# A change to a kernel

A Trainium2 kernel in Tile. Each change is traced through the code before it is run; then its result is given, and at the end why.

## The inputs

From the reference program:

~~~python
kernel_name = 'mk_gnn_resnorm_d1_gnn_r8_42d599'
_drawn_inputs = setup_inputs
def setup_inputs(seed: int=0):
    np.random.seed(seed)
    _w = jnp.asarray
    def _rec_inputs():
        import jax
        import jax.numpy as jnp
        _gk = jax.random.key(seed)
        x = -0.000202 + 1 * jax.random.normal(jax.random.fold_in(_gk, 1), (6250, 128), jnp.float32)
        src = jax.random.randint(jax.random.fold_in(_gk, 2), (100000,), 0, 6250, jnp.int32)
        dst = jnp.minimum((6250 * jax.random.uniform(jax.random.fold_in(_gk, 3), (100000,)) ** 2.0).astype(jnp.int32), 49999)
        _o = jnp.argsort(dst, stable=True)
        src = src[_o]
        dst = dst[_o]
        return (x, src, dst)
    x, src, dst = _rec_inputs()
    def _L0_gnn_setup():
        import jax, jax.numpy as jnp
        import numpy as np
        N_NODES = 6250
        N_EDGES = 100000
        NODE_DIM = 128
        HIDDEN = 256
        def _glorot(key, shape):
            fan_in, fan_out = (shape[0], shape[1])
            lim = np.sqrt(6.0 / (fan_in + fan_out)).astype(np.float32)
            return jax.random.uniform(key, shape, jnp.float32, -lim, lim)
        key = jax.random.key(seed)
        ks = jax.random.split(key, 12)
        node_features = jax.random.normal(ks[0], (N_NODES, NODE_DIM), jnp.float32)
        edge_index = jax.random.randint(ks[1], (2, N_EDGES), 0, N_NODES, jnp.int64)
        return {'node_features': node_features, 'edge_index': edge_index, 'Wm1': _glorot(ks[2], (2 * NODE_DIM, HIDDEN)), 'bm1': jnp.zeros((HIDDEN,), jnp.float32), 'Wm2': _glorot(ks[3], (HIDDEN, HIDDEN)), 'bm2': jnp.zeros((HIDDEN,), jnp.float32), 'Wm3': _glorot(ks[4], (HIDDEN, NODE_DIM)), 'bm3': jnp.zeros((NODE_DIM,), jnp.float32), 'Wn1': _glorot(ks[5], (2 * NODE_DIM, HIDDEN)), 'bn1': jnp.zeros((HIDDEN,), jnp.float32), 'Wn2': _glorot(ks[6], (HIDDEN, NODE_DIM)), 'bn2': jnp.zeros((NODE_DIM,), jnp.float32)}
    _L0_gnn_all = _L0_gnn_setup()
    _L0_gnn_in = {k: v for k, v in _L0_gnn_all.items() if k in ('Wm1', 'bm1', 'Wm2', 'bm2', 'Wm3', 'bm3', 'Wn1', 'bn1', 'Wn2', 'bn2')}
    del _L0_gnn_all
    return {'x': x, 'src': src, 'dst': dst, 'L0_gnn_Wm1': _L0_gnn_in['Wm1'], 'L0_gnn_bm1': _L0_gnn_in['bm1'], 'L0_gnn_Wm2': _L0_gnn_in['Wm2'], 'L0_gnn_bm2': _L0_gnn_in['bm2'], 'L0_gnn_Wm3': _L0_gnn_in['Wm3'], 'L0_gnn_bm3': _L0_gnn_in['bm3'], 'L0_gnn_Wn1': _L0_gnn_in['Wn1'], 'L0_gnn_bn1': _L0_gnn_in['bn1'], 'L0_gnn_Wn2': _L0_gnn_in['Wn2'], 'L0_gnn_bn2': _L0_gnn_in['bn2']}
def setup_inputs(seed=0):
    import zlib
    import numpy as np
    out = dict(_drawn_inputs(seed))
    spreads = {'L0_gnn_bm1': (0.0, 0.79),
     'L0_gnn_bm2': (0.0, 0.382),
     'L0_gnn_bm3': (0.0, 0.382),
     'L0_gnn_bn1': (0.0, 0.1),
     'L0_gnn_bn2': (0.0, 0.1)}
    factors = {}
    for name, (base, spread) in spreads.items():
        noise = np.random.default_rng([zlib.crc32(name.encode()), seed]).standard_normal(out[name].shape)
        drawn = base * np.exp(spread * noise) if base else spread * noise
        out[name] = jnp.asarray(drawn.astype(out[name].dtype))
    for name, factor in factors.items():
        out[name] = (out[name] * factor).astype(out[name].dtype)
    return out
~~~

## The kernel

This version passes the check below. Parts that the changes do not touch are left out, as marked.

~~~python
from contextlib import ExitStack
import concourse.bass as bass
import concourse.tile as tile
from concourse import mybir
from concourse.bass import ds
from concourse.masks import make_identity
from concourse._compat import with_exitstack
F32 = mybir.dt.float32
BF16 = mybir.dt.bfloat16
I32 = mybir.dt.int32
AF = mybir.ActivationFunctionType
ALU = mybir.AluOpType
AX = mybir.AxisListType
ENG = mybir.EngineType
PSUM = bass.MemoryType.PSUM
DRAM = bass.MemoryType.DRAM
P = 128
# ... lines 18 to 21 left out
PAIRED = 82
# ... lines 23 to 40 left out
):
    nc = tc.nc
    N, D = x.shape
    E = src.shape[0]
    H = wm1.shape[1]
    HC = H // P
    GT = 4
    GE = GT * P
    NG = -(-E // GE)
    NGF = E // GE
    LAST = E - NGF * GE
    LT = -(-LAST // P)
    NT = -(-N // P)
    NTF = N // P
    NPAD = NT * P
    NQ = 2 * WN
    R = NG // 2
    assert D == P and HC == 2 and NG == NGF + 1 and NG == 2 * R and R <= P
    assert E % 16 == 0 and (N - 1) + N // 16 * WB + WB < NONE
    assert LT == 2 and N < NONE and GT * WN == P and NTF % 4 == 0 and NT == NTF + 1
    HP = P // 2
    NW = HP // 3 + 1
    FAR = 2 * WN
    assert (N - 1) + N // 16 * WB + WN + WB < NONE
    assert N - 1 + WB <= NPAD and WB + 1 == NW and N - 1 + NW <= NPAD and WN + NONE < 2 ** 15
    CG = 2
    assert NG % CG == 0 and WB < 256
    const = ctx.enter_context(tc.tile_pool(name="const", bufs=1))
    dram = ctx.enter_context(tc.tile_pool(name="dram", bufs=1, space=DRAM))
    srcT = const.tile([P, NG, GT], I32, name="srcT")
    dloc = const.tile([P, NG, GT], F32, name="dloc")
    tbase = const.tile([P, NG, GT], mybir.dt.int16, name="tbase")
    bases_i = const.tile([P, NG * GT], I32, name="bases_i")
    tilei, sumi = bases_i[0:1, :], bases_i[P // 4:P // 4 + 1, :]
    morei = const.tile([1, NG], I32, name="morei")
    groups_i = const.tile([1, 1], I32, name="groups_i")
    x_sb = const.tile([P, NT, D], F32, name="x_sb")
    xT = const.tile([P, NT * P], F32, name="xT")
    acc = const.tile([P, HC + 1, NPAD], F32, name="acc")
    atab = dram.tile([NT * P, H], F32, name="atab")
# ... lines 81 to 88 stand in the diff
    nc.gpsimd.iota(iota_n, pattern=[[0, 1], [1, WN]], base=0, channel_multiplier=0,
                   allow_small_or_imprecise_dtypes=True)
    iota_w = const.tile([P, 1, WN], F32, name="iota_w")
    nc.vector.tensor_copy(iota_w, iota_n)
    nc.vector.memset(iota_n[:, :, WB:], 4.0 * NONE)
    p_i = const.tile([P, 1], I32, name="p_i")
    nc.gpsimd.iota(p_i, pattern=[[0, 1]], base=0, channel_multiplier=1)
    nc.vector.tensor_scalar(p_i, p_i, HP - 1, None, op0=ALU.bitwise_and)
    nc.vector.tensor_scalar(p_i, p_i, 43.0, None, op0=ALU.mult)
    nc.vector.tensor_scalar(p_i, p_i, 7, None, op0=ALU.logical_shift_right)
    iota_p = const.tile([P, 1], F32, name="iota_p")
    past = const.tile([P, 1], F32, name="past")
# ... lines 101 to 117 stand in the diff
    PIECE = NPAD // 8
    blank = [acc[:, c, k * PIECE:(k + 1) * PIECE] for c in range(HC) for k in range(8)]
    EARLY = 5
    for _ in range(EARLY):
        nc.gpsimd.memset(blank.pop(0), 0.0)
    def load_rows(eng, t, edges):
        row = 2 * GE
        full = E // row // 16 * 16
        eng.dma_start(t[:full, :], edges[: full * row].rearrange("(r e) -> r e", e=row))
        for r in range(full, R):
            n = min(row, E - r * row)
            eng.dma_start(t[r:r + 1, :n], edges[r * row:r * row + n].rearrange("(r e) -> r e", r=1))
    w2 = const.tile([P, HC, H], F32, name="w2")
    w3 = const.tile([P, HC, D], F32, name="w3")
# ... lines 132 to 135 left out
    b23 = const.tile([P, 1], F32, name="b23")
    bu1 = const.tile([P, HC], F32, name="bu1")
    wu1 = const.tile([P, 2, H], F32, name="wu1")
    edge = ExitStack()
    ld = edge.enter_context(tc.tile_pool(name="ld", bufs=4, side="right"))
    with tc.tile_pool(name="prep", bufs=1) as prep, tc.tile_pool(
        name="brow", bufs=6
    ) as brow, tc.tile_pool(name="pp", bufs=3, space=PSUM) as pp, tc.tile_pool(
        name="pb", bufs=5, space=PSUM
    ) as pb:
# ... lines 146 to 148 left out
        src_i = prep.tile([R, 2 * GE], I32, name="src_i", tag="src_i")
        dst_i = prep.tile([R, 2 * GE], I32, name="dst_i", tag="dst_i")
        apart = prep.tile([R, 1], F32, name="apart")
        nc.vector.tensor_scalar(apart, row_i[:R], float(PAIRED), float(NONE), op0=ALU.is_ge, op1=ALU.mult)
        nc.vector.tensor_scalar(apart, apart, float(WN - WB), None, op0=ALU.add)
        tail = E // (2 * GE) // 16 * 16
        nc.vector.memset(src_i[tail:, :], 0)
        nc.vector.memset(dst_i[tail:, :], NONE)
        with tc.high_priority():
            nc.scalar.dma_start(w1, wm1.rearrange("(k p) h -> p k h", p=P))
            xb = x[:NTF * P, :].rearrange("(b p i) d -> p b i d", p=P, i=4)
            for i0 in (0, 2):
                nc.sync.dma_start(x_sb[:, i0:i0 + 2, :], xb[:, 0, i0:i0 + 2])
            def load_x(b0, b1, behind=None):
                t0, t1 = 4 * b0, 4 * b1
# ... lines 164 to 187 left out
        RT = 2 * GT
# ... lines 189 to 196 left out
        pair = prep.tile([R, RT // 2, 1], F32, name="pair")
# ... lines 198 to 200 left out
        nc.vector.scalar_tensor_tensor(real, dst_f, float(N), dst_f, op0=ALU.is_lt, op1=ALU.mult)
# ... lines 202 to 217 left out
        SLOT, SLOTS = 2 * 3 * H // 2, 7
# ... lines 219 to 224 left out
        order.enter_context(tc.manual_schedule(engines={ENG.PE}))
        turns = ExitStack()
        turns.enter_context(tc.manual_schedule(engines={ENG.Activation, ENG.Pool}))
        stores = ExitStack()
        stores.enter_context(tc.manual_schedule(engines={ENG.SP}))
        BLOCKS = -(-NT // 4)
# ... lines 231 to 234 left out
        xu = xT, x_sb.rearrange("p t d -> p (t d)")
        def rows_of(tab, t0, m):
# ... lines 237 to 242 left out
            rows = tab[t0 * P:(t0 + 1) * P]
# ... lines 244 to 246 left out
        def products(t0, m, k):
            pbt = pb.tile([P, 2, H], F32, name="pbt")
            for a in range(m):
                nc.tensor.matmul(pbt[:, a, :], xT[:, (t0 + a) * P:(t0 + a + 1) * P], w1[:, k, :],
                                 start=True, stop=True)
            return pbt
        def a_table(t0):
            m = min(2, NT - t0)
            pbt = products(t0, m, 0)
            rows = brow.tile([P, 2, H], F32, name="at", bufs=7)
# ... lines 257 to 263 left out
        def b_table(t0):
# ... lines 265 to 268 left out
            rest = brow.tile([P, 2, H], F32, name="rest", bufs=4)
# ... lines 270 to 274 left out
        def b_terms():
            t0, m, bt, rest = unfinished.pop(0)
# ... lines 277 to 283 left out
        def turn(t0):
            m = min(4, NT - t0)
            w = min(m * P, N - t0 * P)
            pt = pp.tile([P, 4 * P], F32, name="pt", tag="pp")
# ... lines 288 to 309 left out
        def tile_bases():
            nc.scalar.copy(tbase.rearrange("p (r s) j -> p r (s j)", s=2), base)
            nc.scalar.copy(tilei, base[0:1].rearrange("p r w -> p (r w)"))
            far = prep.tile([P, NG, GT], F32, name="far", tag="src_i")
            nc.vector.tensor_scalar(far, dloc, float(WB), float(FAR), op0=ALU.is_ge, op1=ALU.mult)
            nc.vector.tensor_add(dloc, dloc, far)
            low = prep.tile([P, PAIRED * RT // 2, 1], F32, name="low", tag="low")
            both = base[:, :PAIRED].rearrange("p r (q k) -> p (r q) k", k=2)
            nc.vector.tensor_tensor(low, both[:, :, 0:1], both[:, :, 1:2], op=ALU.min)
            nc.vector.tensor_scalar_min(low, low, float(NPAD - WN))
            nc.vector.tensor_tensor(both, both, low.to_broadcast([P, PAIRED * RT // 2, 2]), op=ALU.subtract)
            own = dloc[:, :2 * PAIRED].rearrange("p g j -> p (g j)")
            nc.vector.tensor_add(own, own, base[:, :PAIRED].rearrange("p r w -> p (r w)"))
            one = slice(P // 4, P // 4 + 1)
            nc.vector.tensor_copy(sumi[:, :2 * PAIRED * GT].rearrange("p (q k) -> p q k", k=2),
                                  low[one].to_broadcast([1, PAIRED * RT // 2, 2]))
            nc.vector.tensor_copy(sumi[:, 2 * PAIRED * GT:], base[one, PAIRED:].rearrange("p r w -> p (r w)"))
        def columns(s):
            ps = pp.tile([P, GT, R], F32, name="ps", tag="pp")
            pd = pp.tile([P, GT, R], F32, name="pd", tag="pp")
            for j in range(GT):
                nc.tensor.transpose(pd[:, j, :], dst_f[:, s, j * P:(j + 1) * P], ident[:R, :R])
                nc.tensor.transpose(ps[:, j, :], src_f[:, s, j], ident[:R, :R])
            nc.scalar.copy(srcT.rearrange("p (r s) j -> p s j r", s=2)[:, s], ps)
# ... lines 334 to 337 left out
        def x_part(b, bank, engines):
            n0, n1 = 4 * b * P, min(4 * b * P + 4 * P, N)
            for c, eng in zip((1, 0), engines):
                pxu = bank().rearrange("p t h -> p (t h)")[:, :n1 - n0]
                i = 4 if b < BLOCKS - 1 else 1
                x_matmuls.append(nc.tensor.matmul(
                    pxu.rearrange("p (n i) -> p i n", i=i), wu1[:, 0, c * P:(c + 1) * P],
                    xT[:, n0:n1].rearrange("p (i n) -> p i n", i=i), start=True, stop=True))
                if eng is nc.scalar:
                    nc.scalar.activation(xu[c][:, n0:n1], pxu, AF.Identity, bias=bu1[:, c:c + 1])
                else:
                    nc.vector.tensor_scalar(xu[c][:, n0:n1], pxu, bu1[:, c:c + 1], None, op0=ALU.add)
                yield
        def whole(steps):
            for _ in steps:
# ... lines 353 to 360 stand in the diff
            for h in range(2):
                nc.scalar.dma_start(db[h * HP:(h + 1) * HP], edges[:, :, h].to_broadcast([HP, CG, GE // 2]))
            return db
        chunks = {}
        warm = pp.tile([P, 4 * P], F32, name="warm", tag="pp")
        for n in (6, 2):
            for _ in range(n):
# ... lines 368 to 371 left out
        assert NTF == 48 and BLOCKS == 13
        nc.vector.tensor_copy(blank[0][:R, :1], dst_f[:, 0, :1])
        blank.append(acc[:, HC, SLOTS * SLOT:])
        def b_block(j):
            for t0 in range(4 * j, min(4 * j + 4, NT), 2):
                b_table(t0)
        for i in range(BLOCKS):
            if i in X_LOADS:
                load_x(*X_LOADS[i], behind=i)
                if X_LOADS[i][1] == BLOCKS - 1:
                    nc.sync.dma_start(x_sb[:N - NTF * P, NTF, :], x[NTF * P:, :])
            for n, t0 in enumerate(range(4 * i, min(4 * i + 4, NT), 2)):
                if n == (i == 0) and i + 1 < BLOCKS:
                    turn(4 * i + 4)
                a_table(t0)
            b_stores()
            for _ in range(2 if i < BEHIND else i in (BEHIND, BEHIND + 4)):
                nc.gpsimd.memset(blank.pop(0), 0.0)
# ... lines 390 to 396 left out
            if i == BLOCKS - 1:
                tile_bases()
                nc.gpsimd.tensor_scalar(nb2, nb2, -1.0, None, op0=ALU.mult)
# ... lines 400 to 405 left out
        with tc.manual_schedule(engines={ENG.DVE}):
# ... lines 407 to 414 left out
        turns.enter_context(tc.manual_schedule(engines={ENG.DVE}))
# ... lines 416 to 421 left out
    late = ctx.enter_context(tc.tile_pool(name="late", bufs=1))
    wu2 = late.tile([P, HC, D], F32, name="wu2")
    bu2 = late.tile([P, 1, D], F32, name="bu2")
# ... lines 425 to 427 left out
    with edge, tc.tile_pool(name="wk", bufs=2) as wk, tc.tile_pool(
        name="p1", bufs=1, space=PSUM
    ) as p1, tc.tile_pool(name="p2", bufs=4, space=PSUM) as p2:
# ... lines 431 to 437 left out
        def bank():
            return p2.tile([P, 2, H], F32, name="bank")
        def flat_bank():
            return bank().rearrange("p t h -> p (t h)")
# ... lines 442 to 447 left out
        def fetch(groups, queues, marks={}):
            rows = ld.tile([P, 2, (GT + 1) * H], F32, name="rows", bufs=2)
# ... lines 450 to 477 left out
        def hot_wide(db, pb_cols, dl):
            oht = wk.tile([P, 2, GE // 2], BF16, name="oht")
            for k in range(2):
                part = slice(k * P, (k + 1) * P)
# ... lines 482 to 487 left out
        def first_layer(got, ohts, nts, step):
            ph = p1.tile([P, 2, 2, HC, 2 * P], F32, name="ph")
            for i, ((ag, _), nt) in enumerate(zip(got, nts)):
                for c in range(HC):
                    for j in range(GT):
                        for h in range(nt // 2):
                            half = slice(h * HP, (h + 1) * HP)
# ... lines 495 to 497 left out
            for i, ((_, bw), nt) in enumerate(zip(got, nts)):
                for c in range(HC):
                    for k in range(2):
                        for h in range(nt // 2):
                            half = slice(h * HP, (h + 1) * HP)
# ... lines 503 to 532 left out
        def pair_sums(groups):
            pg = flat_bank()
            for k in range(2):
                for i, (oh, h2, _) in enumerate(groups):
# ... lines 537 to 541 left out
        def pair_window(pts, firsts):
            for q, first in enumerate(firsts):
                window = acc[:, :, ds(first, WN)]
                k = q % 2 * WN
                nc.vector.tensor_add(window, window, pts[q // 2][:, 0, :, k:k + WN])
        def part_of(pgs, nts):
            part = wk.tile([P, 2, H + 1], F32, name="part")
            for i, (pg, nt) in enumerate(zip(pgs, nts)):
                nc.scalar.copy(part[:nt * WN, i], pg[:nt * WN, :H + 1])
            return part
        def turned(part, nts):
            halves = 2 if max(nts) > 2 else 1
            pts = [flat_bank()[:, :2 * (HC + 1) * HP].rearrange("p (g c q) -> p g c q", g=2, q=HP)
                   for _ in range(halves)]
            for i, nt in enumerate(nts):
                for c in range(HC + 1):
                    for r in range(nt // 2):
                        half = slice(r * HP, (r + 1) * HP)
                        rows = part[half, i, c * P:(c + 1) * P] if c < HC else part[half, i, H:].to_broadcast([HP, P])
                        nc.tensor.matmul(pts[r][:, i, c, :], rows, ident[half, half], is_transpose=True,
                                         start=True, stop=True, skip_group_check=True)
            return pts
        def add_up(pts, firsts, nts):
            for i, nt in enumerate(nts):
                for j in range(nt):
                    window = acc[:, :, ds(firsts[i][j], WB)]
                    k = j % 2 * WN
                    nc.vector.tensor_add(window, window, pts[j // 2][:, i, :, k:k + WB])
        def load_bases(ap, n, engine, most=N - 1):
            _, firsts = nc.values_load_multi_w_load_instructions(
                ap[:, :n], engines=(engine,), min_val=0, max_val=most,
# ... lines 573 to 679 stand in the diff
            c, i = divmod(2 * p, CG)
            st[p]["ohts"], st[p]["ohs"] = hot(chunks[c][:, i:i + 2, :], dloc[:, 2 * p:2 * p + 2, :],
                                              iota_w if p < PAIRED else iota_n)
        def summed(p):
            s = st[p]
            groups = [(s["ohs"][i], h2s[i], s["nts"][i]) for i in range(2)]
            return pair_sums(groups) if p < PAIRED else sums(groups)
        def load_firsts(p):
            if p < PAIRED:
                bases = sumi[:, 2 * p * GT:2 * (p + 1) * GT].rearrange("o (q k) -> o q k", k=2)[:, :, 0]
                st[p]["firsts"] = load_bases(bases, GT, ENG.DVE, NPAD - WN)
                return
            st[p]["firsts"] = [load_bases(sumi[:, g * GT:(g + 1) * GT], NTS[g], ENG.DVE) for g in (2 * p, 2 * p + 1)]
        slots = list(range(SLOTS))
        def clear(n):
# ... lines 695 to 702 stand in the diff
                nc.vector.memset(none, NONE)
                nc.sync.dma_start(dpad[E - 16:].rearrange("(p e) -> p e", p=16), none)
                nc.sync.dma_start(dpad[:E].rearrange("(p e) -> p e", p=16), dst.rearrange("(p e) -> p e", p=16))
            if i < NP:
                c = 2 * i // CG + 1
                if 2 * i % CG == 0 and 1 < c < NG // CG:
                    chunks[c] = chunk(c)
                queues = [(nc.sync, ENG.SP), (nc.scalar, ENG.Activation) if i == 0 else (nc.sync, ENG.SP)]
                firsts = [load_bases(tilei[:, g * GT:(g + 1) * GT], NTS[g], eng)
                          for g, (_, eng) in zip((2 * i, 2 * i + 1), queues)]
                st[i] = dict(nts=NTS[2 * i:2 * i + 2])
            p = i - 1
            if p < 0:
                st[i]["got"] = fetch([(srcT[:, 2 * i + k, :], firsts[k]) for k in range(2)], [q for q, _ in queues])
                continue
# ... lines 718 to 737 stand in the diff
                clear(3)
            if p < NP:
                s = st[p]
                s["h1"] = first_layer(s.pop("got"), s.pop("ohts"), s["nts"], p)
            if i < NP:
                st[i]["got"] = fetch([(srcT[:, 2 * i + k, :], firsts[k]) for k in range(2)], [q for q, _ in queues],
                                     paces.pop(i, {}))
            if p == 0:
                whole(x_part(X_FIRST, bank, (nc.scalar, nc.vector)))
            if 0 <= p - 2 < NP:
                pgs, matmul = summed(p - 2)
                pace(p + 2, "sums", 0, matmul)
                st[p - 2]["part"] = part_of(pgs, [GT] if p - 2 < PAIRED else st[p - 2]["nts"])
            if 0 <= p - 1 < NP:
                s = st[p - 1]
                for j, nt in enumerate(s["nts"]):
                    if p == NP and j == 1:
                        load_firsts(NP - 2)
                        load_firsts(NP - 1)
                    second_layer(s["h1"][:, j], h2s[j], nt, p, j * GT * HC)
                    if j == 0:
                        node_steps(p, 1)
            else:
# ... lines 761 to 767 stand in the diff
            low = wk.tile([P, PAIRED * GT, 1], mybir.dt.int16, name="low", bufs=1)
            both = tbase[:, :2 * PAIRED].rearrange("p g (q k) -> p (g q) k", k=2)
            nc.vector.tensor_tensor(low, both[:, :, 0:1], both[:, :, 1:2], op=ALU.min)
            nc.vector.tensor_scalar_min(low, low, float(NPAD - WN))
            own = dloc[:, :2 * PAIRED].rearrange("p g (q k) -> p (g q) k", k=2)
            nc.vector.tensor_tensor(own, own, both, op=ALU.subtract)
            nc.vector.tensor_tensor(own, own, low.to_broadcast([P, PAIRED * GT, 2]), op=ALU.add)
            nc.vector.tensor_scalar(dloc, dloc, -float(FAR), None, op0=ALU.add)
            with tc.For_i(0, NG, 1) as g:
                more = nc.values_load(
                    morei[0:1, ds(g, 1)], min_val=0, max_val=N // 16,
                    skip_runtime_bounds_check_because="the difference of two nodes over 16")
                with tc.For_i(0, more, 1):
                    for t, by in ((tilei[0:1, ds(g * GT, GT)], float(WB)), (tbase[:, ds(g, 1), :], float(WB)),
                                  (dloc[:, ds(g, 1), :], -float(WB))):
                        nc.vector.tensor_scalar(t, t, by, None, op0=ALU.add)
                    idx = wk.tile([P, GT], I32, name="idx", bufs=1)
                    nc.vector.tensor_copy(idx, srcT[:, ds(g, 1), :].rearrange("p o j -> p (o j)"))
                    pbc = wk.tile([P, 2], F32, name="pbc", bufs=1)
                    for h in range(2):
                        half = slice(h * HP, (h + 1) * HP)
                        nc.vector.scalar_tensor_tensor(
                            pbc[half], tbase[half, ds(g, 1), 2 * h:2 * h + 2].rearrange("p o k -> p (o k)"),
                            float(N - 1), iota_p[half].to_broadcast([HP, 2]), op0=ALU.min, op1=ALU.add)
                    dl = wk.tile([P, GT], F32, name="dl", bufs=1)
                    nc.vector.tensor_copy(dl, dloc[:, ds(g, 1), :].rearrange("p o j -> p (o j)"))
                    ti = wk.tile([1, GT], I32, name="ti", bufs=1)
                    nc.vector.tensor_scalar_min(ti, tilei[0:1, ds(g * GT, GT)], float(N - 1))
                    got = fetch([(idx, load_bases(ti, GT, ENG.SP))], [nc.sync])
                    db = wk.tile([P, GE // 2], I32, name="dbw", tag="xd", bufs=1)
                    edges = dpad.rearrange("(o g h e) -> o g h e", o=1, h=2, e=GE // 2)
                    for h in range(2):
                        nc.scalar.dma_start(db[h * HP:(h + 1) * HP], edges[:, ds(g, 1), h].rearrange(
                            "o g e -> o (g e)").to_broadcast([HP, GE // 2]))
                    ohts, oh = hot_wide(db, pbc, dl)
                    h1 = first_layer(got, ohts, [GT], NP)
# ... lines 804 to 988 stand in the diff
def kernel(**inputs):
    import numpy as _np
    import concourse.bacc as _bacc
    import concourse.tile as _tile
    from concourse import mybir as _mybir
    from concourse.bass_utils import run_bass_kernel_spmd as _run
    nc = _bacc.Bacc("TRN2", target_bir_lowering=False, num_devices=1)
    arrays, args = {}, []
    for name in _INS:
        a = _np.ascontiguousarray(inputs[name])
        arrays[f"in_{name}_dram"] = a
        args.append(nc.dram_tensor(f"in_{name}_dram", a.shape, _mybir.dt.from_np(a.dtype), kind="ExternalInput").ap())
    for i, (shape, dtype) in enumerate(_OUTS):
        dt = _mybir.dt.from_np(_np.dtype(dtype))
        args.append(nc.dram_tensor(f"out_{i}_dram", shape, dt, kind="ExternalOutput").ap())
    with _tile.TileContext(nc) as tc:
        kernel_body(tc, *args)
# ... lines 1006 to 1008 left out
~~~

## The check

Each version is built for the chip and then run in the instruction-level simulator with its race detector on. The run must end, and the outputs must be finite and agree with the reference within bounds. A version can fail by a data race, a semaphore race, a deadlock, NaN or inf, wrong values, a read of memory that it has not written, or a refusal by the build. The simulator fills memory that was never written with NaN and refuses most reads of bytes that still belong to an earlier tile. Tile gives a tile its slot at its first write; tiles of one tag take their slots in the order in which the code first writes them, while other ready work may be reordered; a deadlock over slots is found when the kernel is built.

## Change 1, to the kernel above

~~~diff
--- before.py
+++ after.py
@@ -81,8 +81,6 @@
     btab = dram.tile([NPAD, 3, H], BF16, name="btab")
     dpad = dram.tile([NG * GE], I32, name="dpad")
     reltab = dram.tile([NG * GE], BF16, name="reltab")
-    rtab = dram.tile([NT * P], F32, name="rtab")
-    x2tab = dram.tile([NT * P, D], F32, name="x2tab")
     ident = const.tile([P, P], F32, name="ident")
     make_identity(nc, ident)
     iota_n = const.tile([P, 1, WN], F32, name="iota_n")
@@ -101,17 +99,21 @@
     nc.vector.tensor_copy(iota_p, p_i)
     nc.vector.tensor_scalar(past, iota_p, float(WB), 4.0 * NONE, op0=ALU.is_ge, op1=ALU.mult)
     nc.vector.tensor_add(iota_p, iota_p, past)
-    STARTS = [34, 45, 54, 61, 68, 74, 80, 86, 92]
-    DONE = len(STARTS)
+    NB = 4 * P
+    HB = NB // 2
+    STARTS = [34, 45, 54, 61, 68, 74, 79, 84, 88, 92]
+    LATER = [94, 96, 98, 99]
+    PIECES = [(b * NB, (b + 1) * NB) for b in range(len(STARTS))]
+    PIECES += [(PIECES[-1][1] + k * HB, PIECES[-1][1] + (k + 1) * HB) for k in range(len(LATER))]
+    DONE = len(PIECES)
     LATE_MARK = 1024.0
-    assert x.shape[0] // 16 < LATE_MARK
-    NB = 4 * P
+    assert x.shape[0] // 16 < LATE_MARK and 0 < N - PIECES[-1][1] <= P
     row_i = xT[:, DONE:DONE + 1].bitcast(I32)
     passed = xT[:, :DONE]
     nc.gpsimd.iota(row_i, pattern=[[0, 1]], base=0, channel_multiplier=1)
     floor = const.tile([P, 1], F32, name="floor")
-    for b, first in enumerate(STARTS):
-        nc.vector.tensor_scalar(passed[:, b:b + 1], row_i, float(first - 3), float(NB), op0=ALU.is_gt, op1=ALU.mult)
+    for b, (first, (n0, n1)) in enumerate(zip(STARTS + LATER, PIECES)):
+        nc.vector.tensor_scalar(passed[:, b:b + 1], row_i, float(first - 3), float(n1 - n0), op0=ALU.is_gt, op1=ALU.mult)
     nc.vector.tensor_reduce(floor, passed, AX.X, ALU.add)
     eps = const.tile([P, 1], F32, name="eps")
     nc.vector.memset(eps, EPS)
@@ -353,8 +355,8 @@
                 pass
         def bank_pb():
             return pb.tile([P, 2, H], F32, name="pxu", tag="pbt")
-        X_BEHIND, X_FIRST, X_END, X_IN_PUT = [0, 1, 2, 3, 4, 5, 6, 7, 8, 11], 9, 10, 12
-        assert sorted(X_BEHIND + [X_FIRST, X_END, X_IN_PUT]) == list(range(BLOCKS)) and 4 * X_IN_PUT == NTF
+        X_BEHIND, X_FIRST, X_LATER = [0, 1, 2, 3, 4, 5, 6, 7, 8, 11], 9, {20: 10, 24: 12}
+        assert sorted(X_BEHIND + [X_FIRST, *X_LATER.values()]) == list(range(BLOCKS))
         def chunk(c):
             db = ld.tile([P, CG, GE // 2], BF16, name="db", bufs=2)
             edges = reltab.rearrange("(o g h e) -> o g h e", o=1, h=2, e=GE // 2)[:, c * CG:(c + 1) * CG]
@@ -573,107 +575,130 @@
                 skip_runtime_bounds_check_because="the least of a window's destinations, or that "
                 "and further windows, held to the nodes")
             return list(firsts)
-        pieces = [(t, min(t + 4, NTF)) for t in range(0, NTF, 4)] + [(NTF, NT)]
-        twice = {}
-        def double(k, step):
-            t0, t1 = pieces[k]
-            n, r = t1 - t0, min(P, N - t0 * P)
-            def rows(tab):
-                return tab[t0 * P:t0 * P + (n - 1) * P + r, :].rearrange("(t p) d -> p t d", p=r)
-            if step == 0:
-                twice[k] = wk.tile([P, 4, D], F32, name="xd", bufs=1)
-                nc.sync.dma_start(twice[k][:r, :n], rows(x))
-            elif step == 1:
-                nc.vector.scalar_tensor_tensor(twice[k][:r, :n], twice[k][:r, :n], 2.0,
-                                               bu2[:r].to_broadcast([r, n, D]), op0=ALU.mult, op1=ALU.add)
-            else:
-                nc.sync.dma_start(rows(x2tab), twice.pop(k)[:r, :n])
-        HB = NB // 2
-        def node_block(b):
-            n0 = b * NB
-            n1 = n0 + NB
-            rc = wk.tile([P, NB], F32, name="rce", bufs=1)
+        def node_block(n0, n1, room=None, ends=None):
+            w = n1 - n0
+            n, r = -(-w // P), min(P, w)
+            halves = [(a, min(a + HB, w)) for a in range(0, w, HB)]
+            quarters = [(a, min(a + P, w)) for a in range(0, w, P)]
+            rc = wk.tile([P, NB], F32, name="rce", bufs=1) if room is None else xu[1][:, room * NB:(room + 1) * NB]
             u = [xu[c][:, n0:n1] for c in range(HC)]
             y, ms = [], []
             def counts(h):
-                nc.vector.tensor_scalar_max(rc[:, h * HB:(h + 1) * HB], acc[:, HC, n0 + h * HB:n0 + (h + 1) * HB], 1.0)
+                a, z = halves[h]
+                nc.vector.tensor_scalar_max(rc[:, a:z], acc[:, HC, n0 + a:n0 + z], 1.0)
             def inverse(k):
-                nc.vector.reciprocal(rc[:, k * P:(k + 1) * P], rc[:, k * P:(k + 1) * P])
+                a, z = quarters[k]
+                nc.vector.reciprocal(rc[:, a:z], rc[:, a:z])
             def messages(h):
-                a, z = n0 + h * HB, n0 + (h + 1) * HB
-                pm = flat_bank()[:, :HB]
+                a, z = halves[h]
+                pm = flat_bank()[:, :z - a]
                 for c in range(HC):
-                    nc.tensor.matmul(pm, w3[:, c, :], acc[:, c, a:z], start=(c == 0), stop=(c == HC - 1))
-                part = rc[:, h * HB:(h + 1) * HB]
-                nc.vector.scalar_tensor_tensor(pm, acc[:, HC, a:z], b23, pm, op0=ALU.mult, op1=ALU.add)
-                nc.vector.tensor_mul(part, pm, part)
+                    nc.tensor.matmul(pm, w3[:, c, :], acc[:, c, n0 + a:n0 + z], start=(c == 0), stop=(c == HC - 1))
+                nc.vector.scalar_tensor_tensor(pm, acc[:, HC, n0 + a:n0 + z], b23, pm, op0=ALU.mult, op1=ALU.add)
+                nc.vector.tensor_mul(rc[:, a:z], pm, rc[:, a:z])
             def hidden(c):
-                pu = flat_bank()
-                nc.tensor.matmul(pu, wu1[:, 1, c * P:(c + 1) * P], rc, start=True, stop=True)
+                pu = flat_bank()[:, :w]
+                nc.tensor.matmul(pu, wu1[:, 1, c * P:(c + 1) * P], rc[:, :w], start=True, stop=True)
                 nc.vector.tensor_add(u[c], pu, u[c])
                 nc.scalar.activation(u[c], u[c], AF.Relu)
             def load():
-                ms.append(wk.tile([P, 4, 11], F32, name="small", bufs=1))
-                y.append(wk.tile([P, 4, D], F32, name="xd", bufs=1))
-                nc.sync.dma_start(y[0], x[n0:n1, :].rearrange("(t p) d -> p t d", p=P))
+                if room is None:
+                    ms.append(wk.tile([P, 4, 11], F32, name="small", bufs=1)[:r, :n])
+                    y.append(wk.tile([P, 4, D], F32, name="xd", bufs=1)[:r, :n])
+                else:
+                    free = xu[0][:, room * NB:(room + 1) * NB]
+                    ms.append(smalls[:r, room % 4, :n])
+                    y.append(free.rearrange("p (t d) -> p t d", d=D)[:r, :n])
+                nc.sync.dma_start(y[0], x[n0:n1, :].rearrange("(t p) d -> p t d", p=r))
             def doubled():
-                nc.vector.scalar_tensor_tensor(y[0], y[0], 2.0, bu2.to_broadcast([P, 4, D]),
+                nc.vector.scalar_tensor_tensor(y[0], y[0], 2.0, bu2[:r].to_broadcast([r, n, D]),
                                                op0=ALU.mult, op1=ALU.add)
             def second(h):
-                po = flat_bank()[:, :HB].rearrange("p (t d) -> p t d", d=D)
-                for i in range(2):
+                tiles = range(2 * h, min(2 * h + 2, n))
+                po = flat_bank()[:, :HB].rearrange("p (t d) -> p t d", d=D)[:r, :len(tiles)]
+                for i, t in enumerate(tiles):
                     for c in range(HC):
-                        k = (2 * h + i) * P
-                        nc.tensor.matmul(po[:, i, :], u[c][:, k:k + P], wu2[:, c, :],
+                        nc.tensor.matmul(po[:, i, :], u[c][:, t * P:t * P + r], wu2[:, c, :],
                                          start=(c == 0), stop=(c == HC - 1))
-                nc.vector.tensor_add(y[0][:, 2 * h:2 * h + 2, :], y[0][:, 2 * h:2 * h + 2, :], po)
+                part = y[0][:, tiles[0]:tiles[-1] + 1, :]
+                nc.vector.tensor_add(part, part, po)
             def stats(h):
-                for i in (2 * h, 2 * h + 1):
+                for i in range(2 * h, min(2 * h + 2, n)):
                     nc.vector.bn_stats(ms[0][:, i, :6], y[0][:, i, :])
             def deviation():
-                for i in range(4):
+                for i in range(n):
                     nc.vector.bn_aggr(ms[0][:, i, 6:8], ms[0][:, i, :6])
-                nc.scalar.activation(ms[0][:, :, 8], ms[0][:, :, 7], AF.Sqrt, bias=eps)
+                nc.scalar.activation(ms[0][:, :, 8], ms[0][:, :, 7], AF.Sqrt, bias=eps[:r])
             def shift():
                 nc.vector.reciprocal(ms[0][:, :, 9], ms[0][:, :, 8])
                 nc.vector.scalar_tensor_tensor(ms[0][:, :, 10], ms[0][:, :, 6], -1.0, ms[0][:, :, 9],
                                                op0=ALU.mult, op1=ALU.mult)
             def finish():
-                for i in range(4):
-                    nc.scalar.activation(y[0][:, i, :], y[0][:, i, :], AF.Identity,
-                                         bias=ms[0][:, i, 10:11], scale=ms[0][:, i, 9:10])
-                nc.sync.dma_start(out[n0:n1, :].rearrange("(t p) d -> p t d", p=P), y[0])
+                for i, eng in zip(range(n), ends or [nc.scalar] * n):
+                    part, by, to = y[0][:, i, :], ms[0][:, i, 9:10], ms[0][:, i, 10:11]
+                    if eng is nc.scalar:
+                        eng.activation(part, part, AF.Identity, bias=to, scale=by)
+                    else:
+                        eng.tensor_scalar(part, part, by, to, op0=ALU.mult, op1=ALU.add)
+                if r == P:
+                    nc.sync.dma_start(out[n0:n1, :].rearrange("(t p) d -> p t d", p=P), y[0])
+                else:
+                    m = r // 16 * 16
+                    nc.sync.dma_start(out[n0:n0 + m, :], y[0][:m, 0, :])
+                    nc.scalar.dma_start(out[n0 + m:n1, :], y[0][m:, 0, :])
             def x_again():
                 pt = flat_bank()
-                for i in range(4):
-                    nc.tensor.matmul(pt[:, i * P:(i + 1) * P], y[0][:, i, :], ident, is_transpose=True,
+                for i in range(n):
+                    nc.tensor.matmul(pt[:, i * P:i * P + r], y[0][:, i, :], ident[:r, :r], is_transpose=True,
                                      start=True, stop=True, skip_group_check=True)
-                nc.scalar.copy(rc, pt)
+                nc.scalar.copy(rc[:, :w], pt[:, :w])
                 for c in range(HC):
-                    px = flat_bank()
-                    nc.tensor.matmul(px, wu1[:, 0, c * P:(c + 1) * P], rc, start=True, stop=True)
+                    px = flat_bank()[:, :w]
+                    nc.tensor.matmul(px, wu1[:, 0, c * P:(c + 1) * P], rc[:, :w], start=True, stop=True)
                     nc.scalar.activation(u[c], px, AF.Identity, bias=bu1[:, c:c + 1])
+            if n == 4:
+                return [
+                    [(counts, 0), (inverse, 0)], [(inverse, 1)],
+                    [(counts, 1), (inverse, 2)], [(messages, 0)],
+                    [(inverse, 3)], [(messages, 1), (load,)],
+                    [], [(hidden, 0)],
+                    [(doubled,)], [(hidden, 1)],
+                    [], [(second, 0)],
+                    [(stats, 0)], [(second, 1)],
+                    [(stats, 1)], [(deviation,)],
+                    [(shift,)], [(finish,)],
+                ], [(load,), (x_again,)]
             return [
-                ([(counts, 0), (inverse, 0)], [(inverse, 1)]),
-                ([(counts, 1), (inverse, 2)], [(messages, 0)]),
-                ([(inverse, 3)], [(messages, 1), (load,)]),
-                ([], [(hidden, 0)]),
-                ([(doubled,)], [(hidden, 1)]),
-                ([], [(second, 0)]),
-                ([(stats, 0)], [(second, 1)]),
-                ([(stats, 1)], [(deviation,)]),
-                ([(shift,)], [(finish,)]),
+                [(load,), (counts, 0)] + [(inverse, k) for k in range(n)],
+                [(messages, 0)],
+                [(doubled,), (hidden, 0)],
+                [(hidden, 1)],
+                [(second, 0)],
+                [(stats, 0), (deviation,)],
+                [(shift,), (finish,)],
             ], [(load,), (x_again,)]
-        under_way = {}
+        NP = NG // 2
+        LAST_PIECE = (PIECES[-1][1], N)
+        plan = {}
+        def planned(piece, spots, **how):
+            steps = node_block(*piece, **how)[0]
+            assert len(steps) <= len(spots)
+            for spot, calls in zip(spots, steps):
+                plan.setdefault(spot, []).extend(calls)
+        def spots(first):
+            return [(p, where) for p in range(first, NP + 6) for where in range(2)]
+        ROOMS = 6
+        planning = {first: (piece, None if k < ROOMS else k - ROOMS)
+                    for k, (first, piece) in enumerate(zip(STARTS + LATER, PIECES))}
+        planning[NP + 2] = LAST_PIECE, DONE - ROOMS
+        smalls = wk.tile([P, 4, 4, 11], F32, name="smalls", bufs=1)
         def node_steps(p, where):
-            for b, first in enumerate(STARTS):
-                if p == first and where == 0:
-                    under_way[b] = node_block(b)[0]
-                if b in under_way and first <= p < first + len(under_way[b]):
-                    for call, *args in under_way[b][p - first][where]:
-                        call(*args)
-        NP = NG // 2
-        assert PAIRED < NP - 2 and NT // 4 > DONE and STARTS[-1] + 8 <= NP + 2
+            if where == 0 and p in planning:
+                piece, room = planning[p]
+                planned(piece, spots(p), room=room, ends=[nc.scalar, nc.gpsimd] if p > NP else None)
+            for call, *args in plan.pop((p, where), []):
+                call(*args)
+        assert PAIRED < NP - 2 and STARTS[-1] + 8 <= NP + 2 and LATER[-1] <= NP + 1
         NTS = [GT if g < NGF else LT for g in range(NG)]
         st = {}
         def make_hot(p):
@@ -695,8 +720,7 @@
             for _ in range(n):
                 k = slots.pop()
                 nc.vector.memset(acc[:, HC, k * SLOT:(k + 1) * SLOT], 0.0)
-        rest = x_part(X_END, bank, (nc.scalar, nc.scalar))
-        for i in range(NP + 4):
+        for i in range(NP + 7):
             if i == 8:
                 late_loads()
                 none = wk.tile([16, (NG * GE - E) // 16 + 1], I32, name="none", bufs=1)
@@ -718,20 +742,17 @@
             if p == 0:
                 make_hot(0)
             k = p - 3
-            if k >= 0:
+            if 0 <= k < NP:
                 if k < NP - 2:
                     load_firsts(k)
                 pt = turned(st[k]["part"], [GT] if k < PAIRED else st[k]["nts"])
-                if k == NP - 1:
-                    whole(rest)
                 if k < PAIRED:
                     pair_window(pt, st.pop(k)["firsts"])
                 else:
                     add_up(pt, st[k]["firsts"], st.pop(k)["nts"])
             node_steps(p, 0)
-            for step, after in enumerate((10, 12, 13)):
-                if i >= after and (i - after) % 4 == 0 and (i - after) // 4 < len(pieces) - DONE:
-                    double(DONE + (i - after) // 4, step)
+            if p in X_LATER:
+                whole(x_part(X_LATER[p], bank, (nc.scalar, nc.scalar)))
             if p + 1 < NP:
                 make_hot(p + 1)
             if p == 0:
@@ -761,7 +782,7 @@
                 node_steps(p, 1)
             if p in (1, 2):
                 clear(2)
-        assert not st and not slots
+        assert not st and not slots and not plan
         turns.close()
         order.close()
         with tc.If(groups > 0):
@@ -804,185 +825,10 @@
                     second_layer(h1[:, 0], h2s[0], GT, NP, 0)
                     part = part_of(sums([(oh, h2s[0], GT)])[0], [GT])
                     add_up(turned(part, [GT]), [load_bases(ti, GT, ENG.DVE)], [GT])
-            for b in range(DONE):
-                steps, calls = node_block(b)
-                for call, *args in calls + [one for pair in steps for half in pair for one in half if one[0] is not calls[0][0]]:
+            for piece in PIECES + [LAST_PIECE]:
+                steps, calls = node_block(*piece)
+                for call, *args in calls + [one for step in steps for one in step if one[0] is not calls[0][0]]:
                     call(*args)
-    NC = NT * P // P
-    full = NTF * P // NB
-    nodes_of = []
-    for k in range(DONE, full):
-        cuts = [0, NB // 2, NB] if k in (DONE, full - 1) else [0, NB]
-        nodes_of += [(k * NB + a, k * NB + b) for a, b in zip(cuts, cuts[1:])]
-    nodes_of.append((full * NB, N))
-    B = len(nodes_of)
-    SELF = 2
-    HALF_A, HALF_B, T = B - 3, B - 2, B - 1
-    with tc.tile_pool(name="nd", bufs=2) as nd, tc.tile_pool(name="nr", bufs=1) as nr, tc.tile_pool(
-        name="pm", bufs=4, space=PSUM
-    ) as pm, tc.tile_pool(name="pu", bufs=2, space=PSUM) as pu, tc.tile_pool(
-        name="po", bufs=2, space=PSUM
-    ) as po, tc.manual_schedule(engines={ENG.PE}):
-        def size(b):
-            n0, n1 = nodes_of[b]
-            w = n1 - n0
-            return n0, n1, w, -(-w // P), min(P, w)
-        rcol = nr.tile([P, NC], F32, name="rcol")
-        nc.sync.dma_start(rcol, acc[0:1, HC, :NT * P].rearrange("o (p n) -> o p n", n=NC))
-        rrow = rtab.rearrange("(o n) -> o n", o=1)
-        def all_reciprocals():
-            nc.vector.tensor_scalar_max(rcol, rcol, 1.0)
-            nc.vector.reciprocal(rcol, rcol)
-            nc.sync.dma_start(rtab.rearrange("(p n) -> p n", n=NC), rcol)
-        def products(b):
-            n0, n1, w, _, _ = size(b)
-            rc = nd.tile([P, NB], F32, name="rc", bufs=4)
-            if b < SELF:
-                nc.vector.tensor_scalar_max(rc[:, :w], acc[:, HC, n0:n1], 1.0)
-                nc.vector.reciprocal(rc[:, :w], rc[:, :w])
-            else:
-                nc.sync.dma_start(rc[:, :w], rrow[:, n0:n1].to_broadcast([P, w]))
-            pmt = pm.tile([P, NB], F32, name="pmt")
-            for c in range(HC):
-                nc.tensor.matmul(pmt[:, :w], w3[:, c, :], acc[:, c, n0:n1], start=(c == 0), stop=(c == HC - 1))
-            total = nd.tile([P, NB], F32, name="total", bufs=3)
-            nc.vector.scalar_tensor_tensor(total[:, :w], acc[:, HC, n0:n1], b23, pmt[:, :w],
-                                           op0=ALU.mult, op1=ALU.add)
-            agg = nd.tile([P, NB], F32, name="agg", bufs=5)
-            nc.gpsimd.tensor_mul(agg[:, :w], total[:, :w], rc[:, :w])
-            return agg
-        def hidden(b, agg):
-            n0, n1, w, _, _ = size(b)
-            u = nd.tile([P, HC, NB], F32, name="u", bufs=4)
-            for c in range(HC):
-                put = pu.tile([P, NB], F32, name="put")
-                if b == T:
-                    nc.tensor.matmul(put[:, :w], wu1[:, 0, c * P:(c + 1) * P], xT[:, n0:n1], start=True, stop=False)
-                nc.tensor.matmul(put[:, :w], wu1[:, 1, c * P:(c + 1) * P], agg[:, :w], start=b != T, stop=True)
-                if b == T:
-                    nc.scalar.activation(u[:, c, :w], put[:, :w], AF.Relu, bias=bu1[:, c:c + 1])
-                    continue
-                nc.vector.tensor_add(u[:, c, :w], put[:, :w], xu[c][:, n0:n1])
-                nc.scalar.activation(u[:, c, :w], u[:, c, :w], AF.Relu)
-            return u
-        def twice_x(b):
-            n0, n1, _, k, r = size(b)
-            if b >= HALF_A:
-                x2 = nr.tile([P, k, D], F32, name=f"x2_{b}")
-            else:
-                x2 = nd.tile([P, 4, D], F32, name="x2", bufs=3)
-            nc.sync.dma_start(x2[:r, :k], x2tab[n0:n1, :].rearrange("(t p) d -> p t d", p=r))
-            return x2
-        def second(b, u, x2, pot=None):
-            _, _, _, k, r = size(b)
-            added = b >= HALF_A
-            if pot is None:
-                pot = po.tile([P, 4, D], F32, name="pot")
-            for i in range(k):
-                if added:
-                    nc.tensor.matmul(pot[:r, i, :], ident[:r, :r], x2[:r, i, :], start=True, stop=False)
-                for c in range(HC):
-                    nc.tensor.matmul(pot[:r, i, :], u[:, c, i * P:i * P + r], wu2[:, c, :],
-                                     start=(c == 0 and not added), stop=(c == HC - 1))
-            if added:
-                return pot
-            y = nd.tile([P, 4, D], F32, name="y", bufs=3)
-            nc.vector.tensor_add(y[:r, :k, :], x2[:r, :k, :], pot[:r, :k, :])
-            return y
-        def moments(b, y):
-            _, _, _, k, r = size(b)
-            st = nd.tile([P, 4, 6], F32, name="st")
-            mv = nd.tile([P, 4, 2], F32, name="mv", bufs=5)
-            for i in range(k + 1):
-                if i < k:
-                    nc.vector.bn_stats(st[:r, i, :], y[:r, i, :])
-                if i > 0:
-                    nc.vector.bn_aggr(mv[:r, i - 1, :], st[:r, i - 1, :])
-            return mv
-        def deviation(b, mv):
-            _, _, _, k, r = size(b)
-            sd = nd.tile([P, 4], F32, name="sd", bufs=5)
-            nc.scalar.activation(sd[:r, :k], mv[:r, :k, 1], AF.Sqrt, bias=eps[:r])
-            return sd
-        def scaled(b, y, mv, sd, engines):
-            n0, n1, _, k, r = size(b)
-            rs = nd.tile([P, 4], F32, name="rs", bufs=5)
-            nc.vector.reciprocal(rs[:r, :k], sd[:r, :k])
-            if b == T:
-                o = nr.tile([P, 1, D], F32, name="o_t")
-            else:
-                o = nd.tile([P, 4, D], F32, name="o", bufs=4)
-                sh = nd.tile([P, 4], F32, name="sh", bufs=4)
-                nc.vector.scalar_tensor_tensor(sh[:r, :k], mv[:r, :k, 0], -1.0, rs[:r, :k],
-                                               op0=ALU.mult, op1=ALU.mult)
-            for i, eng in zip(range(k), engines):
-                if eng is nc.scalar:
-                    eng.activation(o[:r, i, :], y[:r, i, :], AF.Identity, bias=sh[:r, i:i + 1], scale=rs[:r, i:i + 1])
-                elif eng is nc.gpsimd:
-                    eng.tensor_scalar(o[:r, i, :], y[:r, i, :], rs[:r, i:i + 1], sh[:r, i:i + 1],
-                                      op0=ALU.mult, op1=ALU.add)
-                else:
-                    eng.tensor_scalar(o[:r, i, :], y[:r, i, :], mv[:r, i, 0:1], rs[:r, i:i + 1],
-                                      op0=ALU.subtract, op1=ALU.mult)
-            return o
-        def store(b, o):
-            n0, n1, _, k, r = size(b)
-            if r == P:
-                nc.sync.dma_start(out[n0:n1, :].rearrange("(t p) d -> p t d", p=P), o[:, :k, :])
-            else:
-                m = r // 16 * 16
-                nc.sync.dma_start(out[n0:n0 + m, :], o[:m, 0, :])
-                nc.scalar.dma_start(out[n0 + m:n1, :], o[m:r, 0, :])
-        FORE, BACK, PUT_OFF = 4, 2, 2
-        aggs = {}
-        with tc.manual_schedule(engines={ENG.DVE}):
-            for b in range(FORE):
-                aggs[b] = products(b)
-                if b == 0:
-                    all_reciprocals()
-        us = {}
-        ahead = FORE
-        for b in range(HALF_A):
-            us[b] = hidden(b, aggs.pop(b))
-            if b >= BACK:
-                y = second(b - BACK, us.pop(b - BACK), twice_x(b - BACK))
-                mv = moments(b - BACK, y)
-                store(b - BACK, scaled(b - BACK, y, mv, deviation(b - BACK, mv), [nc.scalar] * 4))
-            if b == PUT_OFF:
-                x2s = {e: twice_x(e) for e in range(HALF_A, B)}
-            else:
-                aggs[ahead] = products(ahead)
-                ahead += 1
-        I, J = HALF_A - 2, HALF_A - 1
-        x2s.update({b: twice_x(b) for b in (I, J)})
-        assert BACK == 2 and ahead == B and set(us) == {HALF_A - 2, HALF_A - 1}
-        with tc.manual_schedule(engines={ENG.DVE, ENG.Activation, ENG.SP}):
-            ys, mvs, sds = {}, {}, {}
-            def measured(b):
-                mvs[b] = moments(b, ys[b])
-                sds[b] = deviation(b, mvs[b])
-            def finish(b, engines):
-                return b, scaled(b, ys.pop(b), mvs.pop(b), sds.pop(b), engines)
-            ys[I] = second(I, us.pop(I), x2s[I])
-            us[HALF_A] = hidden(HALF_A, aggs.pop(HALF_A))
-            measured(I)
-            us[HALF_B] = hidden(HALF_B, aggs.pop(HALF_B))
-            ys[J] = second(J, us.pop(J), x2s[J])
-            store(*finish(I, [nc.gpsimd] * 4))
-            us[T] = hidden(T, aggs.pop(T))
-            measured(J)
-            ys[HALF_A] = second(HALF_A, us.pop(HALF_A), x2s[HALF_A])
-            ys[HALF_B] = second(HALF_B, us.pop(HALF_B), x2s[HALF_B])
-            measured(HALF_A)
-            done_j = finish(J, [nc.gpsimd, nc.scalar, nc.gpsimd, nc.scalar])
-            measured(HALF_B)
-            store(*done_j)
-            store(*finish(HALF_A, [nc.scalar] * 2))
-            ys[T] = second(T, us.pop(T), x2s[T], pm.tile([P, 4, D], F32, name="pot_t", tag="pmt"))
-            measured(T)
-            done_b = finish(HALF_B, [nc.scalar] * 2)
-            store(*finish(T, [nc.vector]))
-            store(*done_b)
 _INS = ['x', 'src', 'dst', 'L0_gnn_Wm1', 'L0_gnn_bm1', 'L0_gnn_Wm2', 'L0_gnn_bm2', 'L0_gnn_Wm3',
         'L0_gnn_bm3', 'L0_gnn_Wn1', 'L0_gnn_bn1', 'L0_gnn_Wn2', 'L0_gnn_bn2']
 _OUTS = [((6250, 128), 'float32')]
~~~

### Trace

**Step 1, the hunks in order.**
- a: DRAM tiles `rtab` and `x2tab` go.
- b: `STARTS` gets ten entries, `LATER` four. `PIECES` and `DONE` change, with columns of `xT` used for `passed` and `row_i`, and the sum `floor`.
- c: `X_LATER` replaces `X_END` and `X_IN_PUT`.
- d: `double` goes. `node_block` takes `(n0, n1, room, ends)`, borrows parts of `xu`, and a `smalls` tile is added in `wk`. `plan` replaces `under_way`.
- e: the loop becomes `range(NP + 7)`, `k` is bounded, and `x_part` runs at p 20 and 24.
- f: the fallback covers every piece, and the whole closing phase (`nd`, `nr`, `pm`, `pu`, `po`) goes.

**Step 2, constants.** N = 6250, NT = 49, NG = 196, NP = 98, WN = 32. `PIECES` holds ten ranges of 512 (0..5120) and four of 256 (5120..6144), so `DONE` = 14. `LAST_PIECE` = (6144, 6250), 106 nodes, so `0 < N - PIECES[-1][1] <= P` holds. The union covers every row of `out` once. `passed` is `xT[:, :14]` and `row_i` is column 14: disjoint, and each column is written by the loop before `tensor_reduce`.

**Step 3, is a piece ever finished before its sums are complete?** At p, pair k = p - 3 is added before `node_steps(p, 0)`. So at p = first, pairs up to first - 3 are in, and the test `is_gt first - 3` demands that later rows start at n1 or above. Destinations follow 6250·(e/100000)².
- first 79: row 77 starts near 3885, needs 3584.
- first 92: row 90 near 5308, needs 5120.
- first 98: row 96 near 6040, needs 5888.
- first 99: row 97 begins at edge 99328, near 6166, needs 6144, a margin of 22 nodes against a spread of about 3.

A miss would be for the marking and the fallback to handle; the lines that compare `floor` are left out. `LAST_PIECE` starts at p = 100, where k = 97, the final pair, has just been added.

**Step 4, does the plan empty?** The loop gives p = -1..103. `spots(p)` runs to NP + 5 = 103, two per p. Piece 9 starts at 92 with 18 steps, ending (100,1). Piece 13 starts at 99 with 7 steps, ending (102,0). The last starts at 100, with 8 spots for 7 steps, ending (103,0). `node_steps(p, 1)` is called in the j == 0 branch while 0 <= p - 1 < 98, and in the `else` from p = 99. All spots are reached, so `not plan` holds. The extra trips add no pair work: `i < NP`, `p < NP`, `0 <= p - 2 < NP` and `0 <= k < NP` guard them. The name asserts give 82 < 96, 100 <= 100 and 99 <= 99.

**Step 5, do the borrowed rooms hold live data?** A room is 512 columns of `xu[1]` for `rc` and of `xu[0]` for `y`. Those columns were piece `room`'s `u`, last read by `second(1)`, step 13, six trips after its start.
- Piece 6, room 0: used from 79; piece 0 read until 40.
- Piece 10, room 4: used from 94; piece 4 until 74.
- Piece 12, room 6: used from 98; piece 6 until 85.
- Piece 13, room 7: used from 99; piece 7 until 90.
- Last, room 8 (4096..4608): used from 100; piece 8 until 94.

No piece's own `u` lies in its room. The matmuls, vector reads and the DMA into `y` touch tracked tiles, and the order in which the code emits them is reader first.

**Step 6, `smalls` overlaps?** The index is `room % 4`. Piece 9 (room 3) and piece 13 (room 7) share index 3, and their lives cross: piece 9 does `stats(1)` at (99,0), `deviation` at (99,1), `shift` at (100,0), `finish` at (100,1). Piece 13's first write of its `ms` is step 5, at (101,1). That is after the finish, so no value is overwritten. The last piece (index 0) follows piece 10, whose `finish` is at (97,0). Piece 12 follows piece 8, done at (96,1).

**Step 7, single-slot tags.** Pieces 0 to 5 use `rce`, `xd`, `small` with bufs=1. The tight spot is piece 4 (start 68) finishing at (76,1) and piece 5 (start 74) loading at step 5, also (76,1). Piece 4 was planned at p = 68, so its `finish` stands earlier in `plan[(76, 1)]`, before `load` first writes the slot. `rce` of piece 4 is last read by `hidden(1)` at (72,1), before 74. No cycle over slots arises. `smalls` has its own tag and costs 704 bytes per partition; the total cannot be formed from the printed lines, and the growth is small.

**Step 8, `x_part` at 20 and 24.** Block 10 writes `xu` columns 5120..5632, needed first at 94. Block 12 has n1 = 6250 and i = 1, which the rearranges accept. It is needed at 100, where `hidden` now adds `u[c]` instead of forming the x product in PSUM. Order (1, 0) puts the write of `xT` after both matmuls read it, so no stale operand results. With 9 in `X_FIRST` and the ten of `X_BEHIND`, all 13 blocks are covered. At this point `turned`'s banks have been consumed by the window adds, and each `bank()` is drained by ScalarE before the later ones need its slot.

**Step 9, shapes for 256 and 106 nodes.** n = 2, r = 128 gives one half and two quarters, so `messages(0)` covers all of it. For 106: n = 1, halves [(0, 106)]; `po` is [106, 1, 128], lhsT `u[c][:, 0:106]`. The bias is `eps[:r]`, and `bu2[:r]` is broadcast to [106, 1, 128]. Each accumulation into `po` closes (c = 0, then 1) before the next column group starts, so a cleared has-written bit harms nothing, as the Trainium skill's PSUM page explains. `finish` stores rows 0..96 from sync and 96..106 from scalar.

**Step 10, is the GpSimd finish legal?** `ends` applies for p = 99 and 100. Piece 13's second tile goes to `gpsimd.tensor_scalar` with `part`, `by`, `to` all in SBUF (`xT` and `smalls`). The Trainium skill's PSUM page bars GpSimd from PSUM only, which is not touched here. The formula y·rs + (-mean·rs) equals the ScalarE form.

**Step 11, first reads.** `y` is filled by `load` before `doubled`. `ms` columns 6, 7 come from `bn_aggr`, 8 from Sqrt, 9 and 10 from `shift`. `rc` is written by `counts` on [:, :w] before `inverse`. No printed line still names `x2tab`, `rtab`, `double` or `X_END`; whether left-out lines do cannot be seen.

**Step 12, the fallback.** `calls + [...]` iterates the flat step lists and skips the second `load`. `x_again` for 106 uses `ident[:r, :r]` and copies only `[:, :w]`, so no unwritten PSUM is read. It rebuilds `u` from `x`, so the overwritten rooms do not matter.

**Step 13, weighing.** No fault was found. The riskiest access is the shared `smalls` index 3 between pieces 9 and 13, closed by `[(stats, 0), (deviation,)]` standing sixth in the short plan, at (101,1), after piece 9's `finish`. What remains is space and unseen names. The forecast is a pass.

Verdict before the run: it passes the check (chance of passing: 86 in 100).

### Result

The version passed the check. It also gave the right result on a Trainium2 chip.

## Why change 1 passed

A near version deadlocked:

~~~text
DeadlockException: Deadlock detected!
Tile xd_18263 (needed by I-18264, InstDMACopy from kernel.py::607) is waiting for a slot of tag 'xd' (without tag= or offset=, a tile's tag is its name) of pool 'wk' (bufs=2); all of that tag's slots are held by xd_17511, xd_18143.
If the tiles on a line above must be live at the same time, raise bufs= for their tag or give some of them another tag.
  line 840, in kernel: with _tile.TileContext(nc) as tc:
~~~

From that version to this one (the hunks that bear on the fault; 2 others are left out):

~~~diff
--- before.py
+++ after.py
@@ -576,10 +576,10 @@
                 "and further windows, held to the nodes")
             return list(firsts)
-        def node_block(n0, n1, ends=None):
+        def node_block(n0, n1, room=None, ends=None):
             w = n1 - n0
             n, r = -(-w // P), min(P, w)
             halves = [(a, min(a + HB, w)) for a in range(0, w, HB)]
             quarters = [(a, min(a + P, w)) for a in range(0, w, P)]
-            rc = wk.tile([P, NB], F32, name="rce", bufs=2)
+            rc = wk.tile([P, NB], F32, name="rce", bufs=1) if room is None else xu[1][:, room * NB:(room + 1) * NB]
             u = [xu[c][:, n0:n1] for c in range(HC)]
             y, ms = [], []
@@ -603,6 +603,11 @@
                 nc.scalar.activation(u[c], u[c], AF.Relu)
             def load():
-                ms.append(wk.tile([P, 4, 11], F32, name="small", bufs=2)[:r, :n])
-                y.append(wk.tile([P, 4, D], F32, name="xd", bufs=2)[:r, :n])
+                if room is None:
+                    ms.append(wk.tile([P, 4, 11], F32, name="small", bufs=1)[:r, :n])
+                    y.append(wk.tile([P, 4, D], F32, name="xd", bufs=1)[:r, :n])
+                else:
+                    free = xu[0][:, room * NB:(room + 1) * NB]
+                    ms.append(smalls[:r, room % 4, :n])
+                    y.append(free.rearrange("p (t d) -> p t d", d=D)[:r, :n])
                 nc.sync.dma_start(y[0], x[n0:n1, :].rearrange("(t p) d -> p t d", p=r))
             def doubled():
@@ -677,14 +682,19 @@
         plan = {}
         def planned(piece, spots, **how):
-            for spot, calls in zip(spots, node_block(*piece, **how)[0]):
+            steps = node_block(*piece, **how)[0]
+            assert len(steps) <= len(spots)
+            for spot, calls in zip(spots, steps):
                 plan.setdefault(spot, []).extend(calls)
         def spots(first):
-            return [(p, where) for p in range(first, NP + 4) for where in range(2)]
-        planning = {first: piece for first, piece in zip(STARTS + LATER, PIECES)}
-        planning[NP + 2] = LAST_PIECE
+            return [(p, where) for p in range(first, NP + 6) for where in range(2)]
+        ROOMS = 6
+        planning = {first: (piece, None if k < ROOMS else k - ROOMS)
+                    for k, (first, piece) in enumerate(zip(STARTS + LATER, PIECES))}
+        planning[NP + 2] = LAST_PIECE, DONE - ROOMS
+        smalls = wk.tile([P, 4, 4, 11], F32, name="smalls", bufs=1)
         def node_steps(p, where):
             if where == 0 and p in planning:
-                ends = [nc.scalar, nc.gpsimd] if p > NP else None
-                planned(planning[p], spots(p), ends=ends)
+                piece, room = planning[p]
+                planned(piece, spots(p), room=room, ends=[nc.scalar, nc.gpsimd] if p > NP else None)
             for call, *args in plan.pop((p, where), []):
                 call(*args)
@@ -711,5 +721,5 @@
                 k = slots.pop()
                 nc.vector.memset(acc[:, HC, k * SLOT:(k + 1) * SLOT], 0.0)
-        for i in range(NP + 5):
+        for i in range(NP + 7):
             if i == 8:
                 late_loads()
~~~

The easiest place to break is the number of `x` tiles alive when long and short pieces overlap.

In the 18-step plan `load` falls two trips after the start and `finish` eight. In the 7-step plan they fall at the start and three trips later. Counted from the code:
- Start 88 holds its tile from (90,1) to (96,1).
- Start 94 takes one at (94,0) and keeps it to (97,0).
- Start 92 asks for one at (94,1).

That is three live tiles. The near version gave `xd` `bufs=2`, and its message shows a third `xd` waiting on two holders. The message does not name the pieces; these three are likely, being the first such triple. Start 88's store follows the waiting load on `nc.sync`; if SP is still held to code order there, the store cannot come first. The lines that close `stores` are left out.

`None if k < ROOMS else k - ROOMS` takes pieces 6 to 13 off the tag, and `LAST_PIECE, DONE - ROOMS` the last, into `free = xu[0][:, room * NB:(room + 1) * NB]`. The six left never need two `xd` slots: starts 68 and 74 meet at (76,1), where `finish` was planned before `load`.

The near version's `zip` over `spots` would also have dropped start 99's `finish` and the last piece's final three steps; not run. `range(first, NP + 6)` in `spots` and the loop's `range(NP + 7)` keep them; `assert len(steps) <= len(spots)` only refuses a plan that does not fit.

The trace in hindsight. The forecast was right. Steps 5 to 7 decided it: borrowed columns dead, shared `smalls` entries separate in time, and `xd` handed over at (76,1) in code order. Step 7 did not ask what two slots without rooms would have done, the near version's fault.

Step 8 has two false trips. "needed first at 94": piece 10's `hidden` is its third step, first read at (95,0). "It is needed at 100": the last piece starts at 100 and its `hidden` first reads at (101,0). Both come long after trips 20 and 24, so the conclusion stands.

The other numbers recount correctly. Step 3 left the `floor` comparison, and step 11 unseen names, to left-out lines; step 7 formed no space total. The pass settles the names and the space.

To carry over. When staged plans of different lengths overlap on one slot tag, tabulate each tile's first-write and last-use trip and count the most alive at once against `bufs`. Where plans are zipped to a limited list of spots, check that the last starts still fit.
